# A change to a kernel

A Trainium2 kernel in Tile. Each change is traced through the code before it is run; then its result is given, and at the end why.

## The inputs

The reference program's inputs, by name, type and shape:

~~~text
x: float32 [8, 256, 512]
ctx_2048: float32 [8, 256, 512]
g_xattn: float32 [2]
g_ffn: float32 [2]
L0_xattn_w: float32 [512]
L0_xattn_u: float32 [512]
L0_ffn_W1: float32 [2048, 512]
L0_ffn_W2: float32 [512, 2048]
L0_ffn_W3: float32 [2048, 512]
L1_xattn_time_decay: float32 [512]
L1_xattn_time_first: float32 [512]
L1_ffn_gate_w: float32 [8, 512]
L1_ffn_w1: float32 [8, 1024, 512]
L1_ffn_w2: float32 [8, 512, 1024]
L1_ffn_w3: float32 [8, 1024, 512]
~~~

## The kernel

This version passes the check below.

~~~python
from contextlib import ExitStack
import concourse.bass as bass
import concourse.tile as tile
from concourse import mybir
from concourse._compat import with_exitstack
from concourse.masks import make_identity
FP = mybir.dt.float32
U32 = mybir.dt.uint32
I32 = mybir.dt.int32
AF = mybir.ActivationFunctionType
ALU = mybir.AluOpType
AX = mybir.AxisListType
PSUM = bass.MemoryType.PSUM
DRAM = bass.MemoryType.DRAM
P = 128
T = 256
NS = 8
NT = NS * T
NB = T // P
D = 512
DC = D // P
TG = 512
NG = 4
H0 = 2048
HH = 1024
KC = HH // P
NE = 8
EPS = 1e-5
NEG = -1e38
JITTER2 = 0.02
MOST = 69.0
PARTS = ((0, 256), (256, 336))
CAP = 592
BLOCKS = -(-CAP // P)
EARLY = (6, 7)
ROW = D + 4
NOBODY = 60000.0
@with_exitstack
def flamingo_kernel(
    ctx: ExitStack,
    tc: tile.TileContext,
    xT: bass.AP,
    ctxT: bass.AP,
    g_xattn: bass.AP,
    g_ffn: bass.AP,
    w0: bass.AP,
    u0: bass.AP,
    W1T: bass.AP,
    W2T: bass.AP,
    W3T: bass.AP,
    td1: bass.AP,
    tf1: bass.AP,
    gateT: bass.AP,
    w1T: bass.AP,
    w2T: bass.AP,
    w3T: bass.AP,
    had: bass.AP,
    out: bass.AP,
):
    nc = tc.nc
    const = ctx.enter_context(tc.tile_pool(name="const", bufs=1))
    work = ctx.enter_context(tc.tile_pool(name="work", bufs=2))
    small = ctx.enter_context(tc.tile_pool(name="small", bufs=2))
    dram = ctx.enter_context(tc.tile_pool(name="dram", bufs=1, space=DRAM))
    ps_gl = ctx.enter_context(tc.tile_pool(name="ps_gl", bufs=3, space=PSUM))
    ps_o = ctx.enter_context(tc.tile_pool(name="ps_o", bufs=3, space=PSUM))
    ps_st = ctx.enter_context(tc.tile_pool(name="ps_st", bufs=2, space=PSUM))
    def v4(name, shape=(P, DC, T)):
        return work.tile(list(shape), FP, tag="v4", name=name, bufs=35)
    def u2(shape, name):
        return work.tile(shape, FP, tag="u2", name=name, bufs=16)
    def h1(width, name):
        return work.tile([P, width], FP, tag="h1", name=name, bufs=17)
    def flat(ap):
        return ap.rearrange("p a t -> p (a t)")
    queue = dram.tile([NE * NT, ROW], FP, name="queue")
    x_in = xT.rearrange("(c p) t -> p c t", p=P)
    ctx_in = ctxT.rearrange("(c p) t -> p c t", p=P)
    x = {}
    def load_x(s):
        x[s] = v4(f"x{s}")
        nc.sync.dma_start(out=x[s], in_=x_in[:, :, s * T : (s + 1) * T])
    def load_ctx(l, s):
        t = v4(f"c{l}_{s}")
        nc.sync.dma_start(out=t, in_=ctx_in[:, :, s * T : (s + 1) * T])
        return t
    def load_first():
        x[0], t = v4("x0"), v4("c0_0")
        for b in range(NB):
            bs = slice(b * P, (b + 1) * P)
            nc.sync.dma_start(out=x[0][:, :, bs], in_=x_in[:, :, bs])
            nc.sync.dma_start(out=t[:, :, bs], in_=ctx_in[:, :, bs])
        return t
    def new_w13(name):
        return tuple(
            [[v4(f"{t}_{name}_{i}{j}", (P, 2, D)) for j in range(2)] for i in range(2)] for t in ("w1", "w3")
        )
    def new_w2(name):
        return [v4(f"w2_{name}_{j}", (P, 2, D)) for j in range(KC // 2)]
    def fill_w13(tiles, *srcs):
        for j in range(2):
            for t, src in zip(tiles, srcs):
                for i in range(2):
                    nc.sync.dma_start(
                        out=t[i][j],
                        in_=src[i * 2 * P : (i + 1) * 2 * P, j * D : (j + 1) * D].rearrange("(c p) h -> p c h", p=P),
                    )
        return tiles
    def fill_w2(tiles, src):
        for j, t in enumerate(tiles):
            dma = nc.sync.dma_start(
                out=t, in_=src[j * 2 * P : (j + 1) * 2 * P, :].rearrange("(k p) d -> p k d", p=P)
            )
        return dma
    def w13_of(w, c, k):
        return w[c // 2][k // 4][:, c % 2, k % 4 * P : (k % 4 + 1) * P]
    def w2_of(w, k):
        return w[k // 2][:, k % 2, :]
    def load_const(src, shape, name):
        t = const.tile(shape, FP, tag=name, name=name)
        nc.scalar.dma_start(out=t, in_=src)
        return t
    first_ctx = load_first()
    w2h = [new_w2(n) for n in "ab"]
    turned = dram.tile([H0, D], FP, name="turned")
    def by_kj(ap, i):
        return ap.rearrange("(k j i) d -> i k j d", j=8, i=16)[i]
    for i in range(16):
        nc.sync.dma_start(out=w2_of(w2h[i // KC], i % KC), in_=by_kj(W2T, i))
    wcol = [load_const(w0, [P, DC], "w0c"), load_const(td1, [P, DC], "w1c")]
    ucol = [load_const(u0, [P, DC], "u0c"), load_const(tf1, [P, DC], "u1c")]
    tgx = load_const(g_xattn.partition_broadcast(P), [P, 2], "tgx")
    tgf = load_const(g_ffn.partition_broadcast(P), [P, 2], "tgf")
    hadm = load_const(had, [P, P], "hadm")
    gate = load_const(gateT, [P, DC, NE], "gate")
    w13 = [fill_w13(new_w13(n), *(w[:, i * HH : (i + 1) * HH] for w in (W1T, W3T))) for i, n in enumerate("ab")]
    load_x(1)
    def constant(shape, name, dt=FP):
        return const.tile(shape, dt, tag=name, name=name)
    mean_m = constant([P, P], "mean_m")
    nc.vector.memset(mean_m, 1.0 / D)
    ones = constant([P, P], "ones")
    nc.vector.memset(ones, 1.0)
    mhalf = constant([P, 1], "mhalf")
    nc.vector.memset(mhalf, -0.5)
    ident = constant([P, P], "ident")
    make_identity(nc, ident)
    before = constant([P, P], "before")
    nc.gpsimd.affine_select(
        out=before, in_=ones, compare_op=ALU.is_gt, fill=0.0, base=0,
        pattern=[[1, P]], channel_multiplier=-1,
    )
    rank = constant([P, NE], "rank")
    home = constant([P, NE], "home")
    for e in range(NE):
        nc.vector.memset(rank[:, e : e + 1], float(NE - e))
        nc.vector.memset(home[:, e : e + 1], float(e * NT))
    token_i = constant([P, NT // P], "token_i", I32)
    nc.gpsimd.iota(token_i, pattern=[[P, NT // P]], base=0, channel_multiplier=1)
    token = constant([P, NT // P], "token")
    taken = constant([P, NB, NE], "taken")
    nc.vector.memset(taken, 0.0)
    empty = u2([P, 1, ROW], "empty")
    nc.gpsimd.memset(empty[:, :, :D], 0.0)
    nc.gpsimd.memset(empty[:, :, D:], NOBODY)
    def clear_queues():
        for e in range(NE):
            with tc.issue_after(latest_load[0].ins):
                nc.sync.dma_start(
                    out=queue[e * NT : e * NT + BLOCKS * P, :].rearrange("(b p) d -> p b d", p=P),
                    in_=empty.to_broadcast([P, BLOCKS, ROW]),
                )
            yield
    had16 = constant([P, P], "had16")
    tgf_half = constant([P, 1], "tgf_half")
    decay = constant([P, DC], "decay")
    less = constant([P, DC], "less")
    more_u = constant([P, DC], "more_u")
    nw0 = constant([P, DC], "nw0")
    nc.vector.tensor_scalar(nw0, wcol[0], -1.0, None, ALU.mult)
    def set_up():
        nc.vector.tensor_copy(token, token_i)
        nc.vector.tensor_tensor(had16, hadm, hadm[:, 112:113].to_broadcast([P, P]), ALU.mult)
        for base, sign in ((0, 1), (15, -1)):
            nc.gpsimd.affine_select(
                out=had16, in_=had16, compare_op=ALU.is_ge, fill=0.0, base=base,
                pattern=[[-16 * sign, 8], [0, 16]], channel_multiplier=sign,
            )
        nc.scalar.activation(tgx, tgx, AF.Tanh)
        nc.scalar.activation(tgf, tgf, AF.Tanh)
        nc.vector.tensor_scalar(tgf_half, tgf[:, 1:2], 0.5, None, ALU.mult)
        nc.scalar.activation(wcol[1], wcol[1], AF.Exp)
        nc.vector.tensor_scalar(wcol[1], wcol[1], -1.0, None, ALU.mult)
        nc.scalar.activation(decay, wcol[1], AF.Exp)
        nc.vector.tensor_scalar(less, ucol[1], -1.0, 0.0, ALU.mult, ALU.min)
        nc.vector.tensor_scalar(more_u, ucol[1], 0.0, None, ALU.min)
    def centre_gate():
        ps = ps_st.tile([P, NE], FP, tag="st", name="gate_mean")
        for c in range(DC):
            nc.tensor.matmul(ps, lhsT=mean_m, rhs=gate[:, c, :], start=(c == 0), stop=(c == DC - 1))
        for c in range(DC):
            nc.vector.tensor_tensor(gate[:, c, :], gate[:, c, :], ps, ALU.subtract)
        yield
    def layernorm(src, dst, name):
        n = src.shape[-1]
        s2 = u2([P, 2, n], f"s2_{name}")
        s1 = h1(n, f"s1_{name}")
        nc.vector.tensor_tensor(s2, src[:, 0:2, :], src[:, 2:4, :], ALU.add)
        nc.vector.tensor_tensor(s1, s2[:, 0, :], s2[:, 1, :], ALU.add)
        yield
        mean = ps_st.tile([P, 1, n], FP, tag="st", name=f"mean_{name}")
        nc.tensor.matmul(mean[:, 0, :], lhsT=mean_m, rhs=s1, start=True, stop=True)
        nc.vector.tensor_tensor(dst, src, mean.to_broadcast([P, DC, n]), ALU.subtract)
        yield
        sq = v4(f"sq_{name}")[:, :, :n]
        nc.scalar.activation(sq, dst, AF.Square)
        q2 = u2([P, 2, n], f"q2_{name}")
        q1 = h1(n, f"q1_{name}")
        nc.vector.tensor_tensor(q2, sq[:, 0:2, :], sq[:, 2:4, :], ALU.add)
        nc.vector.tensor_tensor(q1, q2[:, 0, :], q2[:, 1, :], ALU.add)
        yield
        var = ps_st.tile([P, n // P], FP, tag="st", name=f"var_{name}")
        for b in range(n // P):
            nc.tensor.matmul(
                var[:, b : b + 1], lhsT=q1[:, b * P : (b + 1) * P], rhs=mean_m[:, 0:1], start=True, stop=True
            )
        rs = small.tile([P, n // P], FP, tag="rs", name=f"rs_{name}", bufs=4)
        nc.vector.tensor_scalar(rs, var, EPS, None, ALU.add)
        nc.gpsimd.tensor_tensor(rs, rs, mhalf.to_broadcast([P, n // P]), ALU.pow)
        yield
        rstd = ps_st.tile([P, 1, n], FP, tag="st", name=f"rstd_{name}")
        for b in range(n // P):
            nc.tensor.transpose(rstd[:, 0, b * P : (b + 1) * P], rs[:, b : b + 1].to_broadcast([P, P]), ident)
        nc.vector.tensor_tensor(dst, dst, rstd.to_broadcast([P, DC, n]), ALU.mult)
        yield
    def wkv(l, s, cx=None):
        if cx is None:
            cx = load_ctx(l, s)
        k = v4(f"k{l}_{s}")
        yield from layernorm(x[s], k, f"k{l}_{s}")
        for hf in range(2):
            cs = slice(2 * hf, 2 * hf + 2)
            one = (decayed_max, bounded)[l]
            yield from one(f"{l}_{s}_{hf}", 2 * hf, k[:, cs, :], cx[:, cs, :], x[s][:, cs, :])
    first_k = v4("k0_0")
    carry = {}
    def first_norm(b):
        bs = slice(b * P, (b + 1) * P)
        yield from layernorm(x[0][:, :, bs], first_k[:, :, bs], f"k0_0_{b}")
    def first_wkv(b, hf):
        bs = slice(b * P, (b + 1) * P)
        cs = slice(2 * hf, 2 * hf + 2)
        yield from decayed_max(
            f"0_0_{hf}_{b}", 2 * hf, first_k[:, cs, bs], first_ctx[:, cs, bs], x[0][:, cs, bs], carry, b < NB - 1
        )
    def attend(l, num, den, xx):
        nc.vector.reciprocal(den, den)
        yield
        nc.vector.tensor_tensor(num, num, den, ALU.mult)
        nc.vector.scalar_tensor_tensor(xx, num, tgx[:, l : l + 1], xx, ALU.mult, ALU.add)
        yield
    def decayed_max(name, c0, kk, vv, xx, carry=None, more=False):
        width = kk.shape[-1]
        old = carry.get(c0) if carry else None
        o, a2, e2, ev, p, q = (u2([P, 2, width + 1], f"{n}_{name}") for n in ("o", "a2", "e2", "ev", "p", "q"))
        dd = u2([P, 2, width], f"dd_{name}")
        nc.vector.memset(a2[:, :, 0:1], 0.0)
        if old is None:
            nc.vector.memset(o[:, :, 0:1], NEG)
            for t in (e2, ev):
                nc.vector.memset(t[:, :, 0:1], 0.0)
        else:
            for i, t in enumerate((o, e2, ev)):
                nc.scalar.copy(t[:, :, 0:1], old[:, i, :, :])
        for j in range(2):
            nc.vector.tensor_tensor_scan(
                o[:, j, 1:], wcol[0][:, c0 + j : c0 + j + 1].to_broadcast([P, width]), kk[:, j, :],
                NEG if old is None else old[:, 0, j, :], ALU.add, ALU.max,
            )
        nc.vector.tensor_tensor(dd, kk, o[:, :, :width], ALU.subtract)
        yield
        for j in range(2):
            c = c0 + j
            nc.scalar.activation(a2[:, j, 1:], dd[:, j, :], AF.Relu, bias=nw0[:, c : c + 1])
            nc.scalar.activation(e2[:, j, 1:], dd[:, j, :], AF.Relu, scale=-1.0, bias=wcol[0][:, c : c + 1])
        nc.scalar.activation(a2[:, :, 1:], a2[:, :, 1:], AF.Exp, scale=-1.0)
        nc.scalar.activation(e2[:, :, 1:], e2[:, :, 1:], AF.Exp, scale=-1.0)
        for j in range(2):
            c = c0 + j
            nc.vector.tensor_scalar(dd[:, j, :], dd[:, j, :], ucol[0][:, c : c + 1], MOST, ALU.add, ALU.min)
        nc.scalar.activation(dd, dd, AF.Exp)
        yield
        nc.vector.tensor_tensor(ev[:, :, 1:], e2[:, :, 1:], vv, ALU.mult)
        nc.vector.tensor_tensor_scan(flat(q), flat(a2), flat(e2), 0.0, ALU.mult, ALU.add)
        nc.vector.tensor_tensor_scan(flat(p), flat(a2), flat(ev), 0.0, ALU.mult, ALU.add)
        if more:
            carry[c0] = small.tile([P, 3, 2, 1], FP, tag="carry", name=f"carry_{name}")
            for i, t in enumerate((o, q, p)):
                nc.scalar.copy(carry[c0][:, i, :, :], t[:, :, width:])
        yield
        num, den = ev[:, :, :width], e2[:, :, :width]
        nc.vector.tensor_tensor(den, dd, q[:, :, :width], ALU.add)
        nc.vector.tensor_tensor(num, dd, vv, ALU.mult)
        nc.vector.tensor_tensor(num, num, p[:, :, :width], ALU.add)
        yield from attend(0, num, den, xx)
    def bounded(name, c0, kk, vv, xx):
        e1, e2, ev = (u2([P, 2, T], f"{n}_{name}") for n in ("e1", "e2", "ev"))
        p, q = (u2([P, 2, T + 1], f"{n}_{name}") for n in "pq")
        nc.vector.memset(q[:, :, 0:1], 1.0)
        nc.vector.tensor_copy(p[:, :, 0:1], vv[:, :, 0:1])
        for j in range(2):
            c = c0 + j
            nc.scalar.activation(e1[:, j, :], kk[:, j, :], AF.Exp, bias=less[:, c : c + 1])
            nc.scalar.activation(e2[:, j, :], kk[:, j, :], AF.Exp, bias=more_u[:, c : c + 1])
        yield
        nc.vector.tensor_tensor(ev, e1, vv, ALU.mult)
        for new, src in ((q, e1), (p, ev)):
            for j in range(2):
                c = c0 + j
                nc.vector.tensor_tensor_scan(
                    new[:, j, 1:], decay[:, c : c + 1].to_broadcast([P, T]), src[:, j, :], 0.0, ALU.mult, ALU.add
                )
        yield
        nc.vector.tensor_tensor(ev, e2, vv, ALU.mult)
        nc.vector.tensor_tensor(e2, e2, q[:, :, :T], ALU.add)
        nc.vector.tensor_tensor(ev, ev, p[:, :, :T], ALU.add)
        yield from attend(1, ev, e2, xx)
    def transform(mat, i, scale):
        w = w2_of(w2h[i // KC], i % KC)
        ps = ps_o.tile([P, D], FP, tag="o", name=f"fw_{i}")
        nc.tensor.matmul(ps, lhsT=mat, rhs=w, start=True, stop=True)
        nc.scalar.activation(w, ps, AF.Copy, scale=scale)
    def fwht_kj():
        for i in range(16):
            transform(hadm, i, 1.0)
            if i % 4 == 3:
                lo = i - 3
                for m in range(lo, i + 1):
                    nc.sync.dma_start(out=by_kj(turned, m), in_=w2_of(w2h[m // KC], m % KC))
            yield
    latest_load = [None]
    def fwht_i():
        for h in range(2):
            latest_load[0] = fill_w2(w2h[h], turned[h * HH : (h + 1) * HH, :])
        yield
        for k in range(16):
            transform(had16, k, 0.5 / H0 ** 0.5)
            yield
    def dispatch(s):
        stats = small.tile([P, NB, 6], FP, tag="stats", name=f"stats_{s}")
        stat = small.tile([P, NB, 2], FP, tag="stat", name=f"stat_{s}")
        rs = small.tile([P, NB, 1], FP, tag="rs_t", name=f"rs_t_{s}")
        shift = small.tile([P, NB, 1], FP, tag="shift", name=f"shift_{s}")
        xts = []
        for b in range(NB):
            tp = ps_st.tile([P, D], FP, tag="st", name=f"xt_{s}_{b}")
            for c in range(DC):
                nc.tensor.transpose(tp[:, c * P : (c + 1) * P], x[s][:, c, b * P : (b + 1) * P], ident)
            xt = u2([P, D], f"xr_{s}_{b}")
            nc.scalar.copy(xt, tp)
            r0 = (s * NB + b) * P
            nc.sync.dma_start(out=out[r0 : r0 + P, :], in_=xt)
            nc.vector.bn_stats(stats[:, b, :], xt)
            nc.vector.bn_aggr(stat[:, b, :], stats[:, b, :])
            xts.append(xt)
            yield
        nc.vector.tensor_scalar(rs, stat[:, :, 1:2], EPS, None, ALU.add)
        nc.gpsimd.tensor_tensor(rs[:, :, 0], rs[:, :, 0], mhalf.to_broadcast([P, NB]), ALU.pow)
        lg_ps = ps_st.tile([P, NB, NE], FP, tag="st", name=f"lg_{s}")
        for b in range(NB):
            for c in range(DC):
                nc.tensor.matmul(
                    lg_ps[:, b, :],
                    lhsT=x[s][:, c, b * P : (b + 1) * P],
                    rhs=gate[:, c, :],
                    start=(c == 0),
                    stop=(c == DC - 1),
                )
        yield
        nc.vector.scalar_tensor_tensor(shift, stat[:, :, 0:1], -1.0, rs, ALU.mult, ALU.mult)
        def full(name):
            return small.tile([P, NB, NE], FP, tag=name, name=f"{name}_{s}")
        def col(name):
            return small.tile([P, NB, 1], FP, tag=name, name=f"{name}_{s}")
        def wide(t):
            return t.to_broadcast([P, NB, NE])
        def each(t):
            return t.rearrange("p (o e) -> p o e", o=1).to_broadcast([P, NB, NE])
        lg, ab, fac, df, pos, sel = (full(n) for n in ("lg", "ab", "fac", "df", "pos", "sel"))
        oh = [full("oh0"), full("oh1")]
        mx, sm = col("mx"), col("sm")
        meta = small.tile([P, NB, 4], FP, tag="meta", name=f"meta_{s}")
        nc.vector.tensor_copy(meta[:, :, 0], token[:, s * NB : (s + 1) * NB])
        nc.vector.tensor_tensor(lg, lg_ps, wide(rs), ALU.mult)
        nc.vector.scalar_tensor_tensor(ab, lg, -1.0, lg, ALU.mult, ALU.max)
        for r in range(2):
            nc.vector.tensor_reduce(mx, lg, AX.X, ALU.max)
            nc.vector.tensor_tensor(pos, lg, wide(mx), ALU.is_equal)
            nc.vector.tensor_tensor(pos, pos, each(rank), ALU.mult)
            nc.vector.tensor_reduce(sm, pos, AX.X, ALU.max)
            if r == 0:
                nc.vector.tensor_copy(meta[:, :, 1:2], sm)
            nc.vector.tensor_tensor(oh[r], each(rank), wide(sm), ALU.is_equal)
            nc.vector.tensor_tensor(fac, ab, wide(mx), ALU.max)
            nc.vector.tensor_tensor(df, wide(mx), lg, ALU.subtract)
            nc.vector.scalar_tensor_tensor(fac, fac, JITTER2, df, ALU.mult, ALU.is_ge)
            nc.scalar.activation(df, df, AF.Exp, scale=-1.0)
            nc.vector.tensor_tensor(df, df, fac, ALU.mult)
            nc.vector.tensor_reduce(sm, df, AX.X, ALU.add)
            nc.vector.reciprocal(sm, sm)
            nc.vector.tensor_scalar(meta[:, :, 2 + r : 3 + r], sm, tgf_half, None, ALU.mult)
            if r == 0:
                nc.vector.scalar_tensor_tensor(lg, oh[0], -1e30, lg, ALU.mult, ALU.add)
            yield
        nc.vector.tensor_tensor(sel, oh[0], oh[1], ALU.add)
        nc.vector.tensor_tensor(taken[:, 1, :], taken[:, 0, :], sel[:, 0, :], ALU.add)
        n_ps = ps_st.tile([P, NB, NE], FP, tag="st", name=f"n_{s}")
        nc.tensor.matmul(n_ps, lhsT=before, rhs=sel, start=True, stop=False)
        nc.tensor.matmul(n_ps, lhsT=ones, rhs=taken, start=False, stop=True)
        nc.vector.tensor_tensor(taken[:, 0, :], taken[:, 1, :], sel[:, 1, :], ALU.add)
        nc.vector.tensor_tensor(pos, n_ps, each(home), ALU.add)
        if s == NS - 1:
            nc.vector.tensor_tensor(pos, pos, each(gap), ALU.add)
        places = []
        for r in range(2):
            nc.vector.tensor_tensor(oh[r], oh[r], pos, ALU.mult)
            nc.vector.tensor_reduce(sm, oh[r], AX.X, ALU.add)
            pl = small.tile([P, NB], U32, tag=f"pl{r}", name=f"pl{r}_{s}")
            nc.vector.tensor_copy(pl, sm[:, :, 0])
            places.append(pl)
        yield
        for b in range(NB):
            row = u2([P, ROW], f"row_{s}_{b}")
            nc.scalar.activation(row[:, :D], xts[b], AF.Identity, scale=rs[:, b, :], bias=shift[:, b, :])
            nc.gpsimd.tensor_copy(row[:, D:ROW], meta[:, b, :])
            for r in range(2):
                nc.gpsimd.indirect_dma_start(
                    out=queue[:, :],
                    out_offset=bass.IndirectOffsetOnAxis(ap=places[r][:, b : b + 1], axis=0),
                    in_=row,
                    in_offset=None,
                )
            yield
    latest = [None]
    def hidden(xn, w1, w3, k, width, name, t=None, both=None):
        if both is not None:
            gp, lp = both[:, 0, :], both[:, 1, :]
        elif 2 * width <= 512:
            both = ps_gl.tile([P, 2, width], FP, tag="gl", name=f"gl_{name}")
            gp, lp = both[:, 0, :], both[:, 1, :]
        else:
            gp = ps_gl.tile([P, width], FP, tag="gl", name=f"gp_{name}")
            lp = ps_gl.tile([P, width], FP, tag="gl", name=f"lp_{name}")
        for ps, w in ((gp, w1), (lp, w3)):
            for c in range(DC):
                latest[0] = nc.tensor.matmul(ps, lhsT=w13_of(w, c, k), rhs=xn(c)[:, :width], start=(c == 0), stop=(c == DC - 1))
        if t is None:
            t = h1(width, f"t_{name}")
        nc.scalar.activation(t, gp, AF.Tanh, scale=0.5)
        nc.vector.scalar_tensor_tensor(t, t, 1.0, gp, ALU.add, ALU.mult)
        nc.vector.tensor_tensor(t, t, lp, ALU.mult)
        return t
    def run(bg, n):
        for _ in range(n):
            if next(bg, bg) is bg:
                return
    def chain(*gens):
        for gen in gens:
            yield from gen
    def take(gen):
        for _ in gen:
            pass
    xns = {}
    def first_ffn_norm(b):
        bs = slice(b * P, (b + 1) * P)
        yield from layernorm(x[0][:, :, bs], xns[0][:, :, bs], f"f_0_{b}")
    def ffn_norm(s):
        xns[s] = v4(f"xn_{s}")
        yield from layernorm(x[s], xns[s], f"f_{s}")
    def first_ffn_hidden(bg, fw, n):
        hs = [h1(T, f"t_f0_{k}") for k in range(2 * KC)]
        for b in range(NB):
            bs = slice(b * P, (b + 1) * P)
            for k in range(2 * KC):
                if k % 2 == 0:
                    ps = ps_gl.tile([P, 4, P], FP, tag="gl", name=f"gl_f0_{k}_{b}")
                both = ps[:, 2 * (k % 2) : 2 * (k % 2) + 2, :]
                hidden(lambda c: xns[0][:, c, bs], *w13[k // KC], k % KC, P, f"f0_{k}_{b}", hs[k][:, bs], both)
                run(bg[b], n)
                if b and k >= KC:
                    with tc.issue_after(latest[0].ins):
                        run(fw, 2)
            if b < NB - 1:
                take(bg[b])
        return hs
    def ffn_hidden(s, bg, n):
        hs = []
        for k in range(2 * KC):
            hs.append(hidden(lambda c: xns[s][:, c, :], *w13[k // KC], k % KC, T, f"f{s}_{k}"))
            run(bg, n)
        return hs
    def ffn_out(s, hs, bg, n):
        for c in range(DC):
            o = ps_o.tile([P, T], FP, tag="o", name=f"o_f{s}_{c}")
            for k in range(2 * KC):
                nc.tensor.matmul(
                    o, lhsT=w2_of(w2h[k // KC], k % KC)[:, c * P : (c + 1) * P], rhs=hs[k],
                    start=(k == 0), stop=(k == 2 * KC - 1),
                )
                if k % 4 == 3:
                    run(bg, n)
            nc.vector.scalar_tensor_tensor(
                x[s][:, c, :], o, tgf[:, 0:1], x[s][:, c, :], ALU.mult, ALU.add
            )
    experts = {}
    def new_expert(name):
        return (*new_w13(name), new_w2(name))
    def fill_expert(tiles, e):
        fill_w13(tiles, w1T[e], w3T[e])
        fill_w2(tiles[2], w2T[e])
        return tiles
    def load_expert(e):
        experts[e] = fill_expert(new_expert(f"e{e}"), e)
    def unpack(e, mt, n, name):
        who = small.tile([P, n], U32, tag="who", name=f"who_{name}", bufs=9)
        nc.gpsimd.tensor_copy(who, mt[:, :, 0])
        wt, wb = (small.tile([P, n], FP, tag=t, name=f"{t}_{name}", bufs=9) for t in ("wt", "wb"))
        first = float(NE - e)
        nc.vector.scalar_tensor_tensor(wt, mt[:, :, 1], first, mt[:, :, 2], ALU.is_equal, ALU.mult)
        nc.vector.scalar_tensor_tensor(wb, mt[:, :, 1], first, mt[:, :, 3], ALU.not_equal, ALU.mult)
        nc.vector.tensor_tensor(wt, wt, wb, ALU.add)
        return who, wt
    def turn(r, dsts, name, rows=P):
        tp = ps_st.tile([P, DC, P], FP, tag="st", name=f"rt_{name}")
        for c in range(DC):
            nc.tensor.transpose(tp[:, c, :rows], r[:rows, c * P : (c + 1) * P], ident[:rows, :rows])
        for dst, cs in dsts:
            nc.scalar.copy(dst, tp[:, cs, :rows])
    parts, metas, halves, sums = {}, {}, {}, {}
    def prepare(e, i):
        lo, width = PARTS[i]
        name = f"{e}_{i}"
        n = -(-width // P)
        mt = small.tile([P, n, 4], FP, tag="mt", name=f"mt_{name}", bufs=9)
        r0 = e * NT + lo
        nc.sync.dma_start(out=mt, in_=queue[r0 : r0 + n * P, D:ROW].rearrange("(b p) d -> p b d", p=P))
        metas[name] = unpack(e, mt, n, f"e{name}")
        per = DC if DC * width <= DC * T else 2
        tiles = [v4(f"q_{name}_{j}") for j in range(DC // per)]
        views = [
            t.rearrange("p c t -> p (c t)")[:, : per * width].rearrange("p (c t) -> p c t", c=per)
            for t in tiles
        ]
        yield
        for b in range(n):
            rows = min(P, width - b * P)
            bs = slice(b * P, b * P + rows)
            r = u2([P, D], f"r_{name}_{b}")
            nc.sync.dma_start(out=r[:rows, :], in_=queue[r0 + b * P : r0 + b * P + rows, :D])
            dsts = [(v[:, :, bs], slice(j * per, (j + 1) * per)) for j, v in enumerate(views)]
            turn(r, dsts, f"{name}_{b}", rows)
            yield
        parts[name] = lambda c: views[c // per][:, c % per, :]
        halves[name] = views
    def old_rows(who, b, end, name):
        g = u2([P, D], f"g_{name}")
        nc.gpsimd.indirect_dma_start(
            out=g, out_offset=None, in_=out[:end, :],
            in_offset=bass.IndirectOffsetOnAxis(ap=who[:, b : b + 1], axis=0),
            bounds_check=end - 1, oob_is_err=False,
        )
        return g
    def new_rows(who, b, g, end):
        nc.gpsimd.indirect_dma_start(
            out=out[:end, :],
            out_offset=bass.IndirectOffsetOnAxis(ap=who[:, b : b + 1], axis=0),
            in_=g, in_offset=None, bounds_check=end - 1, oob_is_err=False,
        )
    def compute(weights, xq, wt, g, width, name, bg=iter(()), n=0, leave=None):
        w1, w3, w2 = weights
        blocks = [(b, min(P, width - b * P)) for b in range(len(g))]
        ys = [ps_o.tile([P, D], FP, tag="o", name=f"y_{name}_{b}") for b, _ in blocks]
        ts = []
        def add(k, b, rows):
            nc.tensor.matmul(
                ys[b][:rows, :], lhsT=ts[k][:, b * P : b * P + rows], rhs=w2_of(w2, k),
                start=(k == 0), stop=(k == KC - 1),
            )
        for k in range(KC):
            ts.append(hidden(xq, w1, w3, k, width, f"{name}_{k}"))
            if k > 0 and leave is None:
                for block in blocks:
                    add(k - 1, *block)
            run(bg, n)
        for b, rows in blocks:
            for k in range(KC - 1 if leave is None else 0, KC):
                add(k, b, rows)
            if leave is not None:
                weigh(g[b], ys[b], wt, b, rows)
                leave(b)
        if leave is None:
            for b, rows in blocks:
                weigh(g[b], ys[b], wt, b, rows)
    HALF = PARTS[1][1] // 2
    def sum_weights(e):
        out = []
        for n, w in zip("13", experts[e]):
            (a11, a21), (a12, a22) = w
            s1, s2, s4 = (v4(f"s{i}_{n}_{e}", (P, 2, D)) for i in (1, 2, 4))
            nc.vector.tensor_tensor(s1, a21, a22, ALU.add)
            yield
            nc.vector.tensor_tensor(s2, s1, a11, ALU.subtract)
            yield
            nc.vector.tensor_tensor(s4, a12, s2, ALU.subtract)
            out.append((a11, a12, a22, s1, s2, a21, s4))
            yield
        sums[e] = out
    def last_sum(e):
        for a11, *_, s3, _ in sums[e]:
            nc.vector.tensor_tensor(s3, a11, s3, ALU.subtract)
    def sum_tokens(name):
        b1, b2 = halves[name]
        (b11, b12), (b21, b22) = ((b[:, :, :HALF], b[:, :, HALF:]) for b in (b1, b2))
        t1, t2, t3, t4 = (
            t[:, i, :, :] for t in (u2([P, 2, 2, HALF], f"ta_{name}"), u2([P, 2, 2, HALF], f"tb_{name}")) for i in range(2)
        )
        nc.vector.tensor_tensor(t1, b12, b11, ALU.subtract)
        nc.vector.tensor_tensor(t2, b22, t1, ALU.subtract)
        nc.vector.tensor_tensor(t3, b22, b12, ALU.subtract)
        nc.vector.tensor_tensor(t4, b21, t2, ALU.subtract)
        return b11, b21, b22, t1, t2, t3, t4
    def compute_paired(e, tokens, wt, g, name, leave=None):
        w2 = experts[e][2]
        width = 2 * HALF
        blocks = [(b, min(P, width - b * P)) for b in range(len(g))]
        ys = [ps_o.tile([P, D], FP, tag="o", name=f"y_{name}_{b}") for b, _ in blocks]
        b11, b21, b22, t1, t2, t3, t4 = tokens
        ts = {}
        def add(k, b, rows):
            nc.tensor.matmul(
                ys[b][:rows, :], lhsT=ts[k][:, b * P : b * P + rows], rhs=w2_of(w2, k),
                start=(k == 0), stop=(k == KC - 1),
            )
        def product(ps, to, k, weights, toks):
            for c in range(2):
                nc.tensor.matmul(
                    ps[:, to, :], lhsT=weights[:, c, k * P : (k + 1) * P], rhs=toks[:, c, :],
                    start=(c == 0), stop=(c == 1),
                )
        def twice(t):
            return t.to_broadcast([P, 2, HALF])
        def six(k, n):
            a11, a12, a22, s1, s2, s3, s4 = sums[e][n]
            r = u2([P, 4, HALF], f"h{n}_{name}_{k}")
            ps = ps_gl.tile([P, 3, HALF], FP, tag="gl", name=f"pa{n}_{name}_{k}")
            product(ps, 0, k, a11, b11)
            product(ps, 1, k, a12, b21)
            product(ps, 2, k, s2, t2)
            nc.scalar.copy(r[:, 1, :], ps[:, 0, :])
            nc.vector.tensor_tensor(r[:, 0:4:3, :], ps[:, 1:3, :], twice(r[:, 1:2, :]), ALU.add)
            yield
            ps = ps_gl.tile([P, 3, HALF], FP, tag="gl", name=f"pb{n}_{name}_{k}")
            product(ps, 0, k, s1, t1)
            product(ps, 1, k, s3, t3)
            product(ps, 2, k, s4, b22)
            nc.vector.tensor_tensor(r[:, 1:3, :], ps[:, 0:2, :], twice(r[:, 3:4, :]), ALU.add)
            nc.vector.tensor_tensor(r[:, 3, :], ps[:, 1, :], r[:, 1, :], ALU.add)
            nc.vector.tensor_tensor(r[:, 1, :], ps[:, 2, :], r[:, 1, :], ALU.add)
            yield r
        late = []
        def put(n):
            for _ in range(min(n, len(late))):
                add(*late.pop(0))
        for k in range(KC // 2):
            last = k == KC // 2 - 1
            rs = []
            for n in range(2):
                both = six(k, n)
                next(both)
                put(2 * n if not last else 0)
                rs.append(next(both))
            put(2 if not last else 0)
            ps = ps_gl.tile([P, 2, HALF], FP, tag="gl", name=f"pc_{name}_{k}")
            for n in range(2):
                product(ps, n, k, sums[e][n][2], t4)
            put(len(late))
            for n in range(2):
                nc.vector.tensor_tensor(rs[n][:, 2, :], ps[:, n, :], rs[n][:, 2, :], ALU.add)
            t = u2([P, 4, HALF], f"t_{name}_{k}")
            nc.scalar.activation(t, rs[0], AF.Tanh, scale=0.5)
            nc.vector.scalar_tensor_tensor(rs[0], t, 1.0, rs[0], ALU.add, ALU.mult)
            nc.vector.tensor_tensor(rs[1], rs[0], rs[1], ALU.mult)
            for i, j in enumerate((k, k + 4)):
                ts[j] = rs[1][:, 2 * i : 2 * i + 2, :].rearrange("p a t -> p (a t)")
            if leave is None:
                late += [(j, b, rows) for j in (k, k + 4) for b, rows in blocks]
        put(len(late))
        for b, rows in blocks:
            if leave is not None:
                for i in range(KC):
                    add(i // 2 + i % 2 * 4, b, rows)
            weigh(g[b], ys[b], wt, b, rows)
            if leave is not None:
                leave(b)
    def weigh(g, y, wt, b, rows):
        nc.vector.scalar_tensor_tensor(
            g[:rows, :], y[:rows, :], wt[:rows, b : b + 1], g[:rows, :], ALU.mult, ALU.add
        )
    def expert_part(weights, xq, meta, width, name, bg, n, end=NT, needed=None, last=False):
        who, wt = meta
        blocks = range(-(-width // P))
        g = [old_rows(who, b, end, f"{name}_{b}") for b in blocks]
        if needed is None:
            compute(weights, xq, wt, g, width, name, bg, n)
        else:
            last_sum(weights)
            tokens = sum_tokens(name)
            with tc.If(needed > 0):
                with tc.manual_schedule(engines={mybir.EngineType.PE}):
                    compute_paired(
                        weights, tokens, wt, g, name, (lambda b: new_rows(who, b, g[b], end)) if last else None
                    )
        if not last:
            for b in blocks:
                new_rows(who, b, g[b], end)
    xns[0] = v4("xn_0")
    norm = [first_norm(b) for b in range(NB)]
    half = [[first_wkv(b, hf) for hf in range(2)] for b in range(NB)]
    norm_f = [first_ffn_norm(b) for b in range(NB)]
    fw = fwht_kj()
    with tc.manual_schedule(engines={mybir.EngineType.PE, mybir.EngineType.Activation, mybir.EngineType.DVE}):
        take(norm[0])
        for hf in (0, 1, 0):
            run(half[0][hf], 1)
        set_up()
        run(half[0][1], 1)
        for n, hf in ((4, 0), (2, 0), (2, 1), (2, 0), (2, 1)):
            run(fw, n)
            run(half[0][hf], 1)
            run(norm[1], 1)
        take(fw)
        take(half[0][1])
        for hf in (0, 1, 0, 1, 0):
            run(norm_f[0], 1)
            run(half[1][hf], 1)
    rest = chain(half[1][1], half[1][0], norm_f[1])
    fw = fwht_i()
    run(fw, 1)
    for s in range(NS):
        gens = []
        if s + 1 < NS:
            gens += [wkv(0, s + 1), ffn_norm(s + 1)]
        if s > 0:
            gens += [wkv(1, s - 1), dispatch(s - 1)]
        else:
            gens += [clear_queues(), centre_gate()]
        bg = chain(*gens)
        if s + 2 < NS:
            load_x(s + 2)
        hs = ffn_hidden(s, bg, 2) if s else first_ffn_hidden((rest, bg), fw, 1)
        if s == NS - 1:
            take(bg)
            n_ps = ps_st.tile([P, NE], FP, tag="st", name="n_early")
            nc.tensor.matmul(n_ps, lhsT=ones, rhs=taken[:, 0, :], start=True, stop=True)
            gap = constant([P, NE], "gap")
            nc.vector.memset(gap, 0.0)
            for e in EARLY:
                nc.vector.tensor_scalar(
                    gap[:, e : e + 1], n_ps[:, e : e + 1], -1.0, float(PARTS[0][1]), ALU.mult, ALU.add
                )
            nc.vector.tensor_scalar(gap, gap, 0.0, None, ALU.max)
            bg = chain(*(prepare(e, 0) for e in EARLY))
            load_expert(EARLY[0])
        ffn_out(s, hs, bg, 2)
        take(bg)
    def part(e, i, bg, n, end=NT, needed=None, last=False):
        name = f"{e}_{i}"
        expert_part(experts[e] if needed is None else e, parts[name], metas[name], PARTS[i][1], name, bg, n, end, needed, last)
    bg = chain(wkv(1, NS - 1), dispatch(NS - 1))
    for e in EARLY:
        if e not in experts:
            load_expert(e)
        part(e, 0, bg, 2, NT - T)
    take(bg)
    n_ps = ps_st.tile([P, NE], FP, tag="st", name="n_all")
    nc.tensor.matmul(n_ps, lhsT=ones, rhs=taken[:, 0, :], start=True, stop=True)
    length = constant([P, NE], "length")
    nc.vector.tensor_tensor(length, n_ps, gap, ALU.add)
    over = constant([1, NE], "over")
    nc.vector.tensor_scalar(over, length[0:1, :], float(PARTS[1][0]), None, ALU.is_gt)
    needs = constant([1, NE], "needs", I32)
    nc.vector.tensor_copy(needs, over)
    more = constant([1, NE + 1], "more")
    more_i = constant([1, NE + 1], "more_i", I32)
    def count_overflow():
        nc.vector.memset(more, 0.0)
        for lo in range(CAP, NT, P):
            nc.vector.tensor_scalar(over, length[0:1, :], float(lo), None, ALU.is_gt)
            nc.vector.tensor_tensor(more[:, :NE], more[:, :NE], over, ALU.add)
        nc.vector.tensor_reduce(more[:, NE:], more[:, :NE], AX.X, ALU.add)
        nc.vector.tensor_copy(more_i, more)
    place = constant([P, 1], "place")
    def longer(e, n, spare):
        fill_expert(spare, e)
        nc.vector.tensor_scalar(place, token[:, 0:1], float(CAP), None, ALU.add)
        with tc.For_i(0, n, 1):
            used, row_f = (small.tile([P, 1], FP, tag=t, name=f"{t}_{e}") for t in ("used", "row_f"))
            row_i = small.tile([P, 1], U32, tag="row_i", name=f"row_i_{e}")
            nc.vector.tensor_scalar(row_f, length[:, e : e + 1], -1.0, None, ALU.add)
            nc.vector.tensor_tensor(used, place, row_f, ALU.is_le)
            nc.vector.tensor_tensor(row_f, place, row_f, ALU.min)
            nc.vector.tensor_scalar(row_f, row_f, float(e * NT), None, ALU.add)
            nc.vector.tensor_copy(row_i, row_f)
            nc.vector.tensor_scalar(place, place, float(P), None, ALU.add)
            r = u2([P, ROW], f"r_l{e}")
            nc.gpsimd.indirect_dma_start(
                out=r, out_offset=None, in_=queue[:, :],
                in_offset=bass.IndirectOffsetOnAxis(ap=row_i[:, 0:1], axis=0),
            )
            mt = small.tile([P, 1, 4], FP, tag="mt", name=f"mt_l{e}", bufs=9)
            nc.vector.tensor_copy(mt[:, 0, :], r[:, D:ROW])
            nc.vector.tensor_scalar(mt[:, 0, 0:1], mt[:, 0, 0:1], -NOBODY, None, ALU.add)
            nc.vector.tensor_tensor(mt[:, 0, 0:1], mt[:, 0, 0:1], used, ALU.mult)
            nc.vector.tensor_scalar(mt[:, 0, 0:1], mt[:, 0, 0:1], NOBODY, None, ALU.add)
            meta = unpack(e, mt, 1, f"l{e}")
            t = v4(f"q_l{e}")
            turn(r, [(t[:, :, :P], slice(0, DC))], f"l{e}")
            expert_part(spare, lambda c: t[:, c, :P], meta, P, f"l{e}", iter(()), 0)
    def overflow():
        spare = new_expert("spare")
        total = nc.values_load(more_i[0:1, NE : NE + 1], min_val=0, max_val=NE * -(-(NT - CAP) // P))
        with tc.If(total > 0):
            for e in range(NE):
                n = nc.values_load(more_i[0:1, e : e + 1], min_val=0, max_val=-(-(NT - CAP) // P))
                with tc.If(n > 0):
                    longer(e, n, spare)
    order = [*EARLY, *(e for e in range(NE) if e not in EARLY)]
    todo = [(e, i) for e in order for i in range(len(PARTS)) if i or e not in EARLY]
    busy = [mybir.EngineType.PE, mybir.EngineType.Activation, mybir.EngineType.DVE]
    ready = 0
    def prepare_on(at):
        nonlocal ready
        want = at + 1
        while want < len(todo) and todo[want][1]:
            want += 1
        while ready <= min(want, len(todo) - 1):
            ready += 1
            yield from prepare(*todo[ready - 1])
    take(prepare_on(-1))
    for at, (e, i) in enumerate(todo):
        nxt = order.index(e) + 1
        if nxt == len(EARLY) + 1 and i == 0:
            count_overflow()
            overflow()
        if nxt < NE and order[nxt] not in experts:
            load_expert(order[nxt])
        needed = None
        if i:
            engines = busy + [mybir.EngineType.Pool] * (at == len(todo) - 1)
            needed = nc.values_load(needs[0:1, e : e + 1], engines=engines, min_val=0, max_val=1)
        bg = prepare_on(at)
        if i == 0:
            bg = chain(bg, sum_weights(e))
        elif e in EARLY:
            take(sum_weights(e))
        part(e, i, bg, 2, NT, needed, at == len(todo) - 1)
        take(bg)
def kernel(**inputs):
    import numpy as np
    import concourse.bacc as bacc
    from concourse.bass_utils import run_bass_kernel_spmd
    a = {n: np.asarray(v) for n, v in inputs.items()}
    def cols(v):
        return v.reshape(DC, P).T
    had = np.array([[1.0]], np.float32)
    while had.shape[0] < P:
        had = np.block([[had, had], [had, -had]])
    laid = {
        "xT": a["x"].reshape(-1, D).T,
        "ctxT": a["ctx_2048"].reshape(-1, D).T,
        "g_xattn": a["g_xattn"],
        "g_ffn": a["g_ffn"],
        "w0": cols(a["L0_xattn_w"]),
        "u0": cols(a["L0_xattn_u"]),
        "W1T": a["L0_ffn_W1"].T,
        "W2T": a["L0_ffn_W2"].T,
        "W3T": a["L0_ffn_W3"].T,
        "td1": cols(a["L1_xattn_time_decay"]),
        "tf1": cols(a["L1_xattn_time_first"]),
        "gateT": a["L1_ffn_gate_w"].T.reshape(DC, P, NE).transpose(1, 0, 2),
        "w1T": a["L1_ffn_w1"].transpose(0, 2, 1),
        "w2T": a["L1_ffn_w2"].transpose(0, 2, 1),
        "w3T": a["L1_ffn_w3"].transpose(0, 2, 1),
        "had": had,
    }
    nc = bacc.Bacc("TRN2", target_bir_lowering=False, num_devices=1)
    arrays, args = {}, []
    for name, v in laid.items():
        v = np.ascontiguousarray(v)
        arrays[f"in_{name}"] = v
        args.append(nc.dram_tensor(f"in_{name}", v.shape, mybir.dt.from_np(v.dtype), kind="ExternalInput").ap())
    args.append(nc.dram_tensor("out_0", (NG * TG, D), FP, kind="ExternalOutput").ap())
    with tile.TileContext(nc) as tc:
        flamingo_kernel(tc, *args)
    r = run_bass_kernel_spmd(nc, [arrays], core_ids=[0])
    return r.results[0]["out_0"].reshape(a["x"].shape)
~~~

## The check

Each version is built for the chip and then run in the instruction-level simulator with its race detector on. The run must end, and the outputs must be finite and agree with the reference within bounds. A version can fail by a data race, a semaphore race, a deadlock, NaN or inf, wrong values, a read of memory that it has not written, or a refusal by the build. The simulator fills memory that was never written with NaN and refuses most reads of bytes that still belong to an earlier tile. Tile gives a tile its slot at its first write; tiles of one tag take their slots in the order in which the code first writes them, while other ready work may be reordered; a deadlock over slots is found when the kernel is built.

## Change 1, to the kernel above

~~~diff
--- before.py
+++ after.py
@@ -562,6 +562,8 @@
             yield
         parts[name] = lambda c: views[c // per][:, c % per, :]
         halves[name] = views
+        if i:
+            sum_tokens(name)
     def old_rows(who, b, end, name):
         g = u2([P, D], f"g_{name}")
         nc.gpsimd.indirect_dma_start(
@@ -602,19 +604,20 @@
             for b, rows in blocks:
                 weigh(g[b], ys[b], wt, b, rows)
     HALF = PARTS[1][1] // 2
-    def sum_weights(e):
-        out = []
+    def sum_weights(e, pieces=1):
+        sums[e] = []
         for n, w in zip("13", experts[e]):
             (a11, a21), (a12, a22) = w
             s1, s2, s4 = (v4(f"s{i}_{n}_{e}", (P, 2, D)) for i in (1, 2, 4))
-            nc.vector.tensor_tensor(s1, a21, a22, ALU.add)
-            yield
-            nc.vector.tensor_tensor(s2, s1, a11, ALU.subtract)
-            yield
-            nc.vector.tensor_tensor(s4, a12, s2, ALU.subtract)
-            out.append((a11, a12, a22, s1, s2, a21, s4))
-            yield
-        sums[e] = out
+            sums[e].append((a11, a12, a22, s1, s2, a21, s4))
+        step = D // pieces
+        for lo in range(0, D, step):
+            for a11, a12, a22, s1, s2, a21, s4 in sums[e]:
+                for out, one, two, op in (
+                    (s1, a21, a22, ALU.add), (s2, s1, a11, ALU.subtract), (s4, a12, s2, ALU.subtract)
+                ):
+                    nc.vector.tensor_tensor(*(t[:, :, lo : lo + step] for t in (out, one, two)), op)
+                    yield
     def last_sum(e):
         for a11, *_, s3, _ in sums[e]:
             nc.vector.tensor_tensor(s3, a11, s3, ALU.subtract)
@@ -628,7 +631,7 @@
         nc.vector.tensor_tensor(t2, b22, t1, ALU.subtract)
         nc.vector.tensor_tensor(t3, b22, b12, ALU.subtract)
         nc.vector.tensor_tensor(t4, b21, t2, ALU.subtract)
-        return b11, b21, b22, t1, t2, t3, t4
+        sums[name] = b11, b21, b22, t1, t2, t3, t4
     def compute_paired(e, tokens, wt, g, name, leave=None):
         w2 = experts[e][2]
         width = 2 * HALF
@@ -713,8 +716,8 @@
         if needed is None:
             compute(weights, xq, wt, g, width, name, bg, n)
         else:
+            tokens = sums[name]
             last_sum(weights)
-            tokens = sum_tokens(name)
             with tc.If(needed > 0):
                 with tc.manual_schedule(engines={mybir.EngineType.PE}):
                     compute_paired(
@@ -862,7 +865,7 @@
         if i == 0:
             bg = chain(bg, sum_weights(e))
         elif e in EARLY:
-            take(sum_weights(e))
+            take(sum_weights(e, 1 if e == EARLY[0] else 4))
         part(e, i, bg, 2, NT, needed, at == len(todo) - 1)
         take(bg)
 def kernel(**inputs):
~~~

### Trace

1. Hunks in order.
 - `prepare`: after `halves[name] = views`, `if i: sum_tokens(name)` is added. It touches two tiles of tag `u2` (16 slots) and reads the `q_` tiles of tag `v4` (35 slots).
 - `sum_weights(e, pieces=1)`: it creates all six `v4` tiles, fills `sums[e]` first, then writes column slices of width `D // pieces`.
 - `sum_tokens`: its return becomes `sums[name] = ...`.
 - `expert_part`: `tokens = sums[name]` replaces the call, and `last_sum` now follows the lookup.
 - Last loop: the early experts call `sum_weights(e, 1 if e == EARLY[0] else 4)`.
 - No PSUM tag and no explicit semaphore changes.

2. Names and definition order. `prepare` stands above `sum_tokens` and `HALF`, so could the call come before they exist? The prepares inside the `s` loop are `chain(*(prepare(e, 0) for e in EARLY))`, with i = 0, so the branch is skipped. The first prepare with i = 1 runs in `take(prepare_on(-1))`, far below both definitions. `sum_tokens` contains no `yield`, so a bare call executes its body. The only generators in it are tuple expressions that are unpacked at once.

3. Keys. The dict `sums` now holds integer keys (weights) and string keys (tokens). `prepare` uses `name = f"{e}_{i}"`, and `part` passes the same form to `expert_part`, which reads `sums[name]`. `last_sum(weights)` receives `e`, and `six` reads `sums[e][n]`, both integers. 6 and "6_1" cannot collide.

4. Is every `sums[name]` set before it is read? `todo` is (6,1), (7,1), (0,0), (0,1), (1,0), (1,1), and so on to (5,0), (5,1).
 - `prepare_on(-1)`: want starts at 0, moves past the two entries with i = 1 and stops at 2. It prepares (6,1), (7,1) and (0,0).
 - at = 0 and at = 1: want is 2 and ready is 3, so nothing happens.
 - at = 2: want goes 3 to 4, preparing (0,1) and (1,0).
 - at = 12, part (5,0): want is 13, then 14, where the loop ends; `min` gives 13, so (5,1) is prepared.
 Each is completed at the latest by its `take`, `take(prepare_on(-1))` for the first three and `take(bg)` after the part for the others, and the added call follows the generator's last `yield`, so it is reached. Part (e,1) is always the next or a later trip. The key exists.

5. Bytes that `sum_tokens` reads. For i = 1 the width is 336, and 4 * 336 = 1344 exceeds 4 * 256, so `per = 2` and there are two views [P, 2, 336]. `HALF` is 168, so the slices cover 0..167 and 168..335. Blocks write columns 0..127, 128..255 and 256..335 through `nc.scalar.copy(dst, tp[:, cs, :rows])`. All three are issued before the added call, since the block loop ends first. Tile's tracking of RAW dependencies makes the vector reads wait for these ScalarE copies. No column is unwritten.

6. Can anything overwrite the token tiles or the views between the early sum and `compute_paired`? `ta`, `tb` and the `q_` tiles have their last readers in `product` inside the `If`, and a tile's release depends on all its accessors. The views already lived to that point for b11, b21 and b22. Nothing in the printed lines writes them after `turn`.

7. Slots of `u2`. Longer life is the real risk here.
 - At (6,1): `ta`, `tb` of 6_1 and 7_1 hold 4. `g` takes 3 (blocks 128, 128, 80). Inside the pairing, each k makes two `r` and one `t`, and the previous k's `rs[1]` stays until its late adds. Even counting all four `rs[1]` plus one `rs[0]` and one `t`, the sum is 4 + 3 + 4 + 2 = 13, under 16.
 - During (0,0): `g` 2, `ta` and `tb` 2, plus transient `r` tiles of (0,1) and (1,0), at most 5: 9.
 - At (5,1) with `leave`: 2 + 3 + 4 + 2 = 11.
 - Overflow runs before (0,0): both early pairs are consumed, and `longer` adds only `r` and `g`.
 In each phase program order itself fits. Slots are taken in written order, so the earliest unfinished instruction never waits on a later tile of its tag. PE's manual order within the `If` is also program order. No cycle of waits arises.

8. Slot bytes. A token tile is 2 * 2 * 168 * 4 = 2688 bytes, the same as `r` [P, 4, 168], and was already in this tag. Space does not grow.

9. `v4` order. Before the change, first writes ran s1, s2, s4 for "1", then for "3". With `pieces=1`, `step` is 512, one trip runs the same six instructions, and six yields remain. With `pieces=4`, `step` is 128; trip lo = 0 writes s1, s2, s4 of "1", then of "3", so first writes keep the same order. Creating the tiles earlier takes no slot. At (6,1) the count is 24 weight tiles, 5 `q_` tiles and 6 sums: 35, exactly the limit. Is that tightened? For 6, `pieces` is 1 and the tiles are the same. Expert 0's twelve tiles still come after part 6_1 in the code, whose 12 weights, 6 sums and 2 `q_` tiles become free; the six sums for 7 come next, as before. The total is unaltered.

10. Slice arithmetic for expert 7. lo = 0, 128, 256, 384; the last covers 384..511, so all 512 columns of both chunks are written. `s2` reads the `s1` slice written just before it in the same trip, and `s4` the `s2` slice; the columns match. The argument order is out, one, two, op, as in the old calls. The operands are [P, 2, 128] fp32 SBUF slices starting at partition 0, so both inputs share a start quadrant, which the Trainium skill's vector page asks for. It also warns that VectorE's drain does not protect same-engine read-after-write without a semaphore; Tile tracks that dependency and emits the wait. The loop variable `out` is local to `sum_weights`, as the old list was, so the DRAM `out` is untouched.

11. In-place `last_sum`. It overwrites a21 with a11 - a21, while `s1` needs the original. Could moving it break this? For early experts `take(sum_weights(...))` completes before `part`. For the others, `take(bg)` after part (e,0) at the latest drains the generator before (e,1). All reads of a21, including part (e,0)'s `w13_of` matmuls, precede it in program order, and Tile's WAR tracking orders them. Setting `sums[e]` early exposes nothing, because its readers run only in the later part.

12. Token values. t1..t4 keep their formulas and depend only on the views, and `last_sum` touches only weights. Swapping the two is therefore neutral. The matmul flags and banks in `product` are unaltered.

13. Data read earlier from `queue`? `prepare` reads the same rows at the same point as before; only SBUF arithmetic moved. With unused queue rows cleared to zero over 640 rows per expert, rows 256..591 are finite, also for experts whose `If` is skipped.

14. Weighing. No fault was found. The riskiest new access is the reading of `ta` and `tb` in `product` long after they are written. It closes on the release depending on all accessors and on the 13-of-16 count in step 7. The forecast is that the version passes, with a small remainder for scheduling around the exactly full `v4` tag.

Verdict before the run: it passes the check (chance of passing: 94 in 100).

### Result

The version deadlocked.

~~~text
DeadlockException: Deadlock detected!
Tile w1_e0_00_6045 (needed by I-6057, InstDMACopy from kernel.py::104) is waiting for a slot of tag 'v4' of pool 'work' (bufs=35); all of that tag's slots are held by q_0_0_0_5743, q_6_1_0_5655, q_6_1_1_5656, q_7_1_0_5699, q_7_1_1_5700, s1_1_6_5772, s1_3_6_5775, s2_1_6_5773, s2_3_6_5776, s4_1_6_5774, s4_3_6_5777, w1_e6_00_5005, w1_e6_01_5006, w1_e6_10_5007, w1_e6_11_5008, w1_e7_00_5396, w1_e7_01_5397, w1_e7_10_5398, w1_e7_11_5399, w2_e6_0_5013, w2_e6_1_5014, w2_e6_2_5015, w2_e6_3_5016, w2_e7_0_5404, w2_e7_1_5405, w2_e7_2_5406, w2_e7_3_5407, w3_e6_00_5009, w3_e6_01_5010, w3_e6_10_5011, w3_e6_11 [cut]
Tile h0_6_1_0_5804 (needed by I-5798, BassTileConditionalBlock from kernel.py::721) is waiting for a slot of tag 'u2' of pool 'work' (bufs=16); only 7 of that tag's slots are held (by g_6_1_0_5784, g_6_1_1_5788, g_6_1_2_5792, ta_6_1_5684, ta_7_1_5728, tb_6_1_5685, tb_7_1_5729), but this control-flow block can't start until as many are free as its body uses.
If the tiles on a line above must be live at the same time, raise bufs= for their tag or give some of them another tag.
  line 906, in kernel: with tile.TileContext(nc) as tc:
~~~

## Trying a fix

The message's second line says that `h0_6_1_0`, written in a conditional block, waits for tag `u2`: 7 of 16 slots are held, and the block cannot start until as many are free as its body uses. `take(prepare_on(-1))` prepares (6,1) and (7,1), and the added `if i: sum_tokens(name)` makes two tiles for each. With three `g_6_1` tiles that is 7, leaving 9; the passing kernel held 5, leaving 11. So the block needs 10 or 11 slots free at its start. The `ta_7_1` and `tb_7_1` slots are released only by a later block. The first line, cut at its end, likely follows: `w1_e0_00` needs a slot that expert 6's block would free. A repair must keep expert 7's pair out of that wait; summing it after part (6,1) adds no slots. Later prepares hold one pair at a time.

~~~diff
--- before.py
+++ after.py
@@ -563,5 +563,5 @@
         parts[name] = lambda c: views[c // per][:, c % per, :]
         halves[name] = views
-        if i:
+        if i and e not in EARLY[1:]:
             sum_tokens(name)
     def old_rows(who, b, end, name):
@@ -866,4 +866,6 @@
             bg = chain(bg, sum_weights(e))
         elif e in EARLY:
+            if e in EARLY[1:]:
+                sum_tokens(f"{e}_{i}")
             take(sum_weights(e, 1 if e == EARLY[0] else 4))
         part(e, i, bg, 2, NT, needed, at == len(todo) - 1)
~~~

At the block of (6,1) the held tiles are three `g` and one token pair: 5, leaving 11 as in the passing kernel. The pair of 7_1 is first written after that block and before `expert_part` reads its key. Every later block also meets one pair and three `g`. No space is added, and the `v4` order stays as written. The remaining risk is a scheduling effect of the early sums or the sliced weight sums that the deadlock hid; it weighs little. Chance of passing: 90 in 100.

The patched version passed the check.

The run confirms that both hunks together remove the deadlock; it does not give the block's exact need, and the patched version was not run on a chip. The patch cures the fault for the check. It gives up only the early token sums of (7,1), which now come after part (6,1) but still before `sum_weights` of expert 7. The call in `prepare` stays for (6,1) and for the six experts outside `EARLY`. Only the later paired blocks meet one pair and three `g`; the overflow blocks, written between parts (7,1) and (0,0), meet no token pair. Moving the pair of 7_1 was also not the only possible repair: the message names more `bufs` for the tag or another tag for some of the tiles, and neither was tried.

## Why change 1 failed

The rule that decides the case is in the message: a control-flow block "can't start until as many are free as its body uses". The token tiles of 7_1, which the added call wrote early, were held across the block of (6,1), which never reads them, and only a block placed later in the code could release them.

Before the change the kernel was protected by the place of the call. `expert_part` ran `sum_tokens` just before its own `tc.If`, so each paired block met only its own token pair.

On a chip. The build stops while the instructions are being ordered, so no program exists and nothing reaches a chip.

On a chip. The build stops while the instructions are being ordered, so no program exists and nothing reaches a chip.

The trace in hindsight. Step 7 went wrong. It listed the right holders at (6,1), "`ta`, `tb` of 6_1 and 7_1 hold 4. `g` takes 3", then added a live peak of 6 body tiles to reach 13 under 16. It let tiles inside `with tc.If(needed > 0):` take slots one by one as earlier ones come free, with no count of the slots that the block needs free before it can start.

The code showed the danger: `six` makes one `u2` tile per call, two for each k, and `t` is a third, so 12 over four trips. Twelve is not the exact need, since the kernel before the change passed with fewer free, but it is the warning that a live peak of 6 hid.

Its conclusion "No cycle of waits arises" therefore fails: written order does not help when a tile written before a block is released only after a later one. Step 14 rested on the same count. Step 9's full `v4` tag was likely not where the wait began: the patched version passes with the order of that tag's first writes unchanged.

To carry over. When a change keeps tiles live across a `tc.If` block, count the tag's slots that cannot come free before that block starts, and add all the slots that its body needs at its start; a live peak counted by hand can be too low.
